# A change to a kernel

A Trainium2 kernel in raw Bass. Each change is traced through the code before it is run; then its result is given, and at the end why.

## The inputs

From the reference program:

~~~python
kernel_name = 'mk_adaln_attn_ffn_d1_seqx_r8_0cfcb1'
~~~

The reference program's inputs, by name, type and shape:

~~~text
x: float32 [8, 128, 128]
cond_1024: float32 [8, 128]
L0_cond_Wx: float32 [128, 128]
L0_cond_Wh: float32 [128, 128]
L0_cond_b: float32 [128]
L0_attn_latent_w: float32 [128, 36]
L0_attn_latent_b: float32 [36]
L0_attn_Wd_w: float32 [16, 128, 36]
L0_attn_Wd_b: float32 [16, 36]
L0_attn_out_w: float32 [576, 128]
L0_attn_out_b: float32 [128]
L0_cond2_conv_b: float32 [128]
L0_cond2_Wp: float32 [128, 128]
L0_cond2_bp: float32 [128]
L0_cond2_Ws: float32 [128, 64]
L0_cond2_bs: float32 [64]
L0_cond2_A_log: float32 [64]
L0_cond2_dt_log: float32 [64]
L0_cond2_Wo: float32 [64, 128]
L0_cond2_bo: float32 [128]
L0_ffn_Wqkv: float32 [6, 128, 3072]
L0_ffn_q_scale: float32 [6, 64]
L0_ffn_k_scale: float32 [6, 64]
L0_ffn_Wo: float32 [6, 1024, 128]
L0_ffn_ln_g: float32 [6, 128]
L0_ffn_ln_b: float32 [6, 128]
L0_ffn_W1: float32 [6, 128, 682]
L0_ffn_b1: float32 [6, 682]
L0_ffn_W2: float32 [6, 341, 128]
L0_ffn_b2: float32 [6, 128]
~~~

## The kernel

This version passes the check below. Parts that the changes do not touch are left out, as marked.

~~~python
from contextlib import ExitStack
import concourse.bass as bass
import numpy as np
from concourse import mybir
ALU = mybir.AluOpType
ACT = mybir.ActivationFunctionType
AX_X = mybir.AxisListType.X
F32 = mybir.dt.float32
BF16 = mybir.dt.bfloat16
F32R = mybir.dt.float32r
I32 = mybir.dt.int32
P = 128
NB = 8
T = 128
D = 128
MASKED = -1e30
AH, AL = 16, 36
ODD = 64
SN = 64
DEPTH, FH, FD, WIN = 6, 16, 64, 32
INNER = FH * FD
FI = 341
# ... lines 23 to 29 stand in the diff
TANH_N = (-2.76076847742355e-16, 2.00018790482477e-13, -8.60467152213735e-11, 5.12229709037114e-08,
          1.48572235717979e-05, 6.37261928875436e-04, 4.89352455891786e-03)
TANH_Q = (1.19825839466702e-06, 1.18534705686654e-04, 2.26843463243900e-03, 4.89352518554385e-03)
# ... lines 33 to 35 left out
REST_BANKS_H, REST_BANKS_X = (2, 3), (4, 6)
# ... lines 37 to 42 left out
def constants():
    half = np.arange(0, FD, 2, dtype=np.float32)
    inv_freq = (1.0 / 10000.0 ** (half / FD)).astype(np.float32)
    t = np.arange(T, dtype=np.float32)
    freqs = t[:, None] * inv_freq[None, :]
    base = ((half + 0.4 * FD) / (1.4 * FD)).astype(np.float32)
    power = (t - T // 2) / np.float32(WIN // 2)
# ... lines 50 to 56 stand in the diff
    window = np.where((i < j) | (i > j + WIN), MASKED, 0.0)
    shift = (j == i + 1).astype(np.float32)
    return {
# ... lines 60 to 69 left out
def heads_of(tile, n, d=FD):
    return tile.rearrange("p (h d) -> p h d", d=d)
def program(nc, A, out):
    ctx = ExitStack()
    with ctx:
        def sb(name, shape, dt=F32):
            return ctx.enter_context(nc.sbuf_tensor(name, shape, dt))
        def sem(name):
            return ctx.enter_context(nc.semaphore(name))
        bank = ctx.enter_context(nc.psum_tensor("bank", [P, 8, BANK], F32))
# ... lines 80 to 109 left out
        w1 = sb("w1", [D, 2, 2 * FI])
        b1 = sb("b1", [P, 2, 2 * FI])
# ... lines 112 to 115 left out
        qk_scale = sb("qk_scale", [P, 2, DEPTH, FD])
        rope_l = sb("rope_l", [P, DEPTH, 4, FD])
# ... lines 118 to 120 left out
        X = sb("X", [P, NB, D])
# ... lines 122 to 124 left out
        prob = sb("prob", [P, FH * T])
        probT = sb("probT", [P, FH, T])
        att = sb("att", [P, INNER])
        attT = sb("attT", [P, 8, T])
        qT = sb("qT", [P, 8, T])
# ... lines 130 to 136 stand in the diff
        x1T = sb("x1T", [D, 2, NB - 1 + T])
        gate_z = sb("gate_z", [SN, NB * T + 2])
        gate_zb = gate_z[:, 0:NB * T].rearrange("p (b t) -> p b t", t=T)
# ... lines 140 to 150 left out
        ss = sb("ss", [P, 4, 8])
        rs = sb("rs", [P, 4, 8])
        halfs = sb("halfs", [P, 8])
        eps = sb("eps", [P, 1])
        warm = sb("warm", [P, 2])
        qk = sb("qk", [P, 4, BANK])
        xm = sb("xm", [P, 2, D])
# ... lines 158 to 162 left out
        xnT = sb("xnT", [D, T])
# ... lines 164 to 171 left out
        def own(which, *shape):
            size, at = int(np.prod(shape)), own_at[which]
# ... lines 174 to 215 left out
        ring = nc.dram_tensor('diag_ring', (RING, P, 2, NB, D), F32, kind='Internal').ap()
# ... lines 217 to 290 left out
        warm_ready = sem("warm_ready")
        xs_ready = sem("xs_ready")
        xT_ready = sem("xT_ready")
        xsT_ready = sem("xsT_ready")
        qkv_ready = sem("qkv_ready")
        sq_ready = sem("sq_ready")
# ... lines 297 to 318 stand in the diff
        sh_ready = sem("sh_ready")
        st_link = sem("st_link")
        var_ready = sem("var_ready")
# ... lines 322 to 324 left out
        xnT_copied = sem("xnT_copied")
        hg_ready = sem("hg_ready")
# ... lines 327 to 333 left out
        x_ready = sem("x_ready")
# ... lines 335 to 348 left out
        def value(eng, x):
            return x if isinstance(x, int) else eng.snap(x)
        def place(eng, unit):
            return value(eng, unit % NB), value(eng, unit // NB), value(eng, (unit // NB) % 2)
        def one(tile, n):
            return tile[:, n] if isinstance(n, int) else tile[:, bass.ds(n, 1)].rearrange(
                "p a n -> p (a n)")
# ... lines 356 to 360 left out
        def _(sp):
# ... lines 362 to 371 left out
            for n, name in enumerate(("L0_ffn_q_scale", "L0_ffn_k_scale")):
                sp.dma_start(qk_scale[:, n].rearrange("p l d -> p (l d)"),
                             over_rows(A[name].rearrange("l d -> (l d)"), DEPTH * FD)).then_inc(in_const, 16)
# ... lines 375 to 410 left out
            def send_diagonals_x(step, slot):
                for d in range(2):
                    src = x_part[d][:, step, :] if isinstance(step, int) else x_part[d][:, bass.ds(step, 1), :].rearrange(
                        "p a n -> p (a n)")
                    dst = bass.AP(ring.tensor, (slot * P * 2 + d) * NB * D, [[2 * NB * D + 1, P], [D, NB], [1, 1]])
# ... lines 416 to 454 left out
            for layer in range(2, DEPTH):
                sp.wait_ge(in_w, LAYER_LOADS * layer)
                sp.wait_ge(x_ready, NB * layer)
# ... lines 458 to 462 left out
        def _(pool):
# ... lines 464 to 487 left out
            pool.memset(kv_aug[:], 1.0).then_inc(pool_up, 1)
            pool.wait_ge(in_const, IN_CONST)
# ... lines 490 to 496 stand in the diff
            pool.memset(xsT[:], 0.0)
            pool.memset(decay[:], 1.0).then_inc(pool_up, 1)
            pool.wait_ge(pool_up, 2)
            pool.memset(decay[:, :, 0:1], 0.0)
            for layer in range(DEPTH):
                for n in range(2):
                    pool.tensor_tensor(rope_l[:, layer, 2 * n:2 * n + 2, :], rope[:, 2 * n:2 * n + 2, :],
                                       qk_scale[:, n, layer, :].unsqueeze(1).to_broadcast([P, 2, FD]), ALU.mult)
            pool.wait_ge(cond_ready, 1)
            for k in range(NB):
                pool.tensor_scalar(conv_w[:, k, :], wp[:], condT[:, k:k + 1], None, ALU.mult)
            def triangle(n, src, half, done):
                rows = slice(4 * half, 4 * half + 4)
                pool.tensor_tensor(tri[n][:, rows, :], upto[:].unsqueeze(1).to_broadcast([P, 4, D]),
                                   src[:, rows].unsqueeze(2).to_broadcast([P, 4, D]), ALU.mult).then_inc(done, 1)
            def place_sums_x(half, count):
# ... lines 513 to 515 left out
                pool.tensor_tensor(adds[1][:, rows, :, 1], src,
                                   offset[:, 0:1].unsqueeze(2).to_broadcast([P, 4, D]), ALU.add)
                pool.tensor_scalar(adds[1][:, rows, 0:D - 1, 2], src[:, :, 0:D - 1], -1.0, OFFSET, ALU.mult, ALU.add).then_inc(
                    sum_placed[1], 1)
            def diagonal(n, d, half, values, done):
                rows = slice(4 * half, 4 * half + 4)
                pool.tensor_tensor(diag[n][:, d, rows, :], eye[:].unsqueeze(1).to_broadcast([P, 4, D]),
                                   values.unsqueeze(2).to_broadcast([P, 4, D]), ALU.mult).then_inc(done, 1)
            def minus_h(count):
                pool.wait_ge(guess_placed, count)
                pool.tensor_tensor(adds[0][:, 0:4, 0:D - 1, 2], adds[0][:, 0:4, 0:D - 1, 1],
                                   signs[:, 1:2].unsqueeze(2).to_broadcast([P, 4, D - 1]), ALU.mult).then_inc(minus_placed[0], 1)
# ... lines 528 to 530 left out
            pool.tensor_scalar(minus_eye, eye[:], -1.0, None, ALU.mult).then_inc(rnn_const, 1)
# ... lines 532 to 538 left out
            with pool.Fori(0, T) as t:
                this, two = value(pool, t + 1), value(pool, 2 * t)
# ... lines 541 to 560 left out
            pool.tensor_tensor(x_tok[:], x_tok[:], outb[:].unsqueeze(1).to_broadcast([P, NB, D]),
                               ALU.add).then_inc(pool_up, 1)
            def keep(i, par, new, mid, old, ahead):
                if mid:
                    pool.wait_ge(a_x1, value(pool, i))
                    pool.tensor_copy(one(X1, value(pool, i - 1)), x1s[:, 1 - par, :]).then_inc(a_kept, 1)
            slots(pool, NB, 3, keep)
            def slot(i, par, new, score, mid, old, ahead):
                def link(ins, semaphore, count):
# ... lines 570 to 589 stand in the diff
                def norm():
                    half = place(pool, i - 2)[2]
                    pool.wait_ge(var_ready, i - 1)
                    link(pool.tensor_tensor(rstd[:, 0:1], mv[:, 1:2], eps[:], ALU.add), ln_link, i - 1)
# ... lines 594 to 603 stand in the diff
        @block.scalar
        def _(act):
            act.wait_ge(xT_pe, 2)
            act.copy(xT[:, 0:T, 4:8].rearrange("c t b -> c b t"), heads_of(bank[:, 1, :], 4, T)).then_inc(xT_sb, 1)
            act.wait_ge(bp_pe, 1)
            act.activation(bpc[:], bank[:, 3, 0:1], ACT.Identity, bias=bp[:], scale=1.0).then_inc(bpc_ready, 1)
            def lower_h():
                for n in range(4, 8):
                    ins = act.activation(diag[0][:, 1, n, :], eye[:], ACT.Copy, scale=part[:, 1, n:n + 1])
                ins.then_inc(diag_lower_h[1], 1)
            def triangle_mid():
                for n in (2, 3):
                    ins = act.activation(tri[0][:, n, :], upto[:], ACT.Copy, scale=h_now[:, n:n + 1])
                ins.then_inc(tri_h_mid, 1)
            def take_sums_x(half, count):
                sums_ = bank[:, SUM_BANKS_X[half], :]
                act.wait_ge(sum_ready[1], count)
                act.activation(guess_x[:, 4 * half:4 * half + 4, 1:], sums_.rearrange("p (n k) -> p n k", k=D),
                               ACT.Identity, bias=offset[:, 1:2], scale=1.0).then_inc(guessed, 1)
                act.activation(bank[:, REST_BANKS_X[half], :], sums_, ACT.Identity, bias=offset[:, 0:1],
                               scale=-1.0).then_inc(less_guess, 1)
            def place_guess_h(half, count):
                act.wait_ge(sum_ready[0], count)
                act.activation(adds[0][:, 4 * half:4 * half + 4, :, 1], bank[:, half, :].rearrange("p (n k) -> p n k", k=D),
                               ACT.Identity, bias=offset[:, 0:1], scale=1.0).then_inc(guess_placed, 1)
            def less_guess_of_h():
                act.activation(bank[:, REST_BANKS_H[1], :], bank[:, 1, :], ACT.Identity, bias=offset[:, 1:2],
                               scale=-1.0).then_inc(less_guess_h, 1)
            def place_minus_h():
                act.activation(adds[0][:, 4:8, 0:D - 1, 2],
                               bank[:, 1, :].rearrange("p (n k) -> p n k", k=D)[:, :, 0:D - 1], ACT.Identity,
                               bias=offset[:, 1:2], scale=-1.0).then_inc(minus_placed[1], 1)
# ... lines 636 to 654 left out
            with act.Fori(0, T) as t:
                this, two = value(act, t + 1), value(act, 2 * t)
# ... lines 657 to 675 left out
            def latent(i, par, new, mid, old, ahead):
                i = value(act, i)
                four = value(act, 4 * i)
                two = value(act, 2 * i)
                def exp(n, sub):
                    act.wait_ge(a_sub, sub)
                    act.activation(prob[:, 1024 * n:1024 * n + 1024], prob[:, 1024 * n:1024 * n + 1024], ACT.Exp,
                                   scale=float(D // AH) ** -0.5).then_inc(a_exp, 1)
                def probs(c):
                    act.wait_ge(a_pT, four + (c - 3))
                    act.copy(probT[:, 4 * c:4 * c + 4, :], heads_of(bank[:, 4 + c % 2, :], 4, T)).then_inc(a_pTe, 1)
                if new:
                    act.wait_ge(a_kv, i + 1)
                    act.activation(kvT[:, par, :], bank[0:ODD + AL, 7, 0:T], ACT.Identity, bias=latb[:],
                                   scale=1.0).then_inc(a_kvT, 1)
                if mid:
                    exp(1, two)
                if new:
                    act.wait_ge(a_kn, i + 1)
                    act.copy(kv_aug[:, par, 0:AL], bank[:, 7, T:T + AL]).then_inc(a_kna, 1)
# ... lines 696 to 698 left out
                if old:
                    act.wait_ge(a_x1T, i - 1)
                    act.copy(x1T[:, par, NB - 1:], bank[:, 1, 0:T]).then_inc(a_x1Te, 1)
# ... lines 702 to 706 left out
                if old:
# ... lines 708 to 711 left out
                    act.activation(one(gate_c, b), bank[SN:2 * SN, 0, 0:T], ACT.Tanh, bias=bpc[SN:2 * SN, :],
                                   scale=1.0).then_inc(g_pre, 1)
                if mid:
                    act.wait_ge(a_zT, two - 1)
                    act.copy(attT[:, 0:3, :], heads_of(bank[:, 4, 0:3 * T], 3, T)).then_inc(a_zTe, 1)
                    act.wait_ge(a_zT, two)
                    act.copy(attT[:, 3, :], bank[:, 5, 0:T])
                    act.copy(attT[0:64, 4, :], bank[0:64, 5, T:2 * T]).then_inc(a_zTe, 1)
# ... lines 720 to 725 left out
            act.activation(gate_e[:], gate_e[:], ACT.Exp, scale=-1.0).then_inc(g_a, 1)
            act.wait_ge(g_a, 2)
            act.activation(gate_e[:], gate_e[:], ACT.Ln, bias=1.0).then_inc(g_a, 1)
            def bring(unit, par):
                act.wait_ge(x_ready, unit + 1)
                act.copy(xs[:, par, :], one(X, place(act, unit)[0])).then_inc(xs_ready, 1)
            def shifted(unit, par):
                act.wait_ge(xT_ready, unit + 1)
                act.copy(xsT[0:64, par, :], bank[0:64, 4, 0:T])
                act.copy(xsT[64:128, par, 1:T], bank[64:128, 4, 0:T - 1]).then_inc(xsT_ready, 1)
            def slot(i, par, new, score, mid, old, ahead):
                i = value(act, i)
                four = value(act, 4 * i)
                two = value(act, 2 * i)
                def square(c):
                    act.wait_ge(qkv_ready, value(act, 6 * i) + (c + 1))
                    if c >= 2 or score:
                        act.wait_ge(ss_ready, four + (c - 1))
                    act.activation(sq[:, c % 2, :], bank[:, c % 2, :], ACT.Square).then_inc(sq_ready, 1)
# ... lines 745 to 769 stand in the diff
                    layer = place(act, i - 3)[1]
# ... lines 771 to 815 stand in the diff
            act.wait_ge(warm_ready, 1)
            slots(act, UNITS, 4, slot)
        @block.vector
        def _(dve):
# ... lines 820 to 822 left out
            dve.tensor_copy(xT[:, 0:T, 0:4].rearrange("c t b -> c b t"), heads_of(bank[:, 0, :], 4, T)).then_inc(xT_sb, 1)
# ... lines 824 to 833 left out
            for link in (2, 3):
                dve.memset(fix_keep[:, :, :, link:10:3], 1.0)
# ... lines 836 to 848 left out
            def open_step(this):
                dve.wait_ge(h_made, this)
                dve.tensor_copy(h_now[:], h_own).then_inc(h_static, 1)
                dve.tensor_tensor(tri[0][:, 0:2, :], upto[:].unsqueeze(1).to_broadcast([P, 2, D]),
                                  h_own[:, 0:2].unsqueeze(2).to_broadcast([P, 2, D]), ALU.mult).then_inc(tri_h_first, 1)
                n_u = upper(part[:, 0, :], h_own)
                after(n_u)
                dve.tensor_tensor(part[:, 1, :], h_own, part[:, 0, :], ALU.subtract).then_inc(split_h, 1)
            def difference_h(half, count):
                sums_ = bank[:, half, :].rearrange("p (n k) -> p n k", k=D)
                dst = bank[:, REST_BANKS_H[half], :].rearrange("p (n k) -> p n k", k=D)
# ... lines 860 to 862 left out
                dve.scalar_tensor_tensor(out=dst[:, :, 1:], in0=sums_[:, :, 0:D - 1], scalar=-OFFSET, in1=placed[:, :, 1:],
                                         op0=ALU.add, op1=ALU.subtract).then_inc(diff_ready, 1)
# ... lines 865 to 872 left out
            def tanh():
# ... lines 874 to 898 left out
                num, den = f_guess[:, :, 1, 3], f_guess[:, :, 2, 3]
# ... lines 900 to 952 left out
            with dve.Fori(0, T // UNROLL) as turn:
                count[0] = 0
                dve.sem_clear(rnn_op)
                for u in range(UNROLL):
                    t = UNROLL * turn + u
                    this, two = value(dve, t + 1), value(dve, 2 * t)
# ... lines 959 to 978 left out
            def maxima(n, ready, done_max, done_sub, count):
                scores = bank[:, 2:4, :].rearrange("p a (h t) -> p (a h) t", t=T)
                dve.wait_ge(ready, count + 1)
                dve.tensor_reduce(mx[:, n, :], scores, AX_X, ALU.max).then_inc(done_max, 1)
                dve.wait_ge(done_max, count + 1)
                dve.tensor_tensor(prob[:, 1024 * n:1024 * n + 1024].rearrange("p (h t) -> p h t", t=T), scores,
                                  mx[:, n, :].unsqueeze(2).to_broadcast([P, 8, T]), ALU.subtract).then_inc(done_sub, 1)
            def latent(i, par, new, mid, old, ahead):
                i = value(dve, i)
                if new:
                    for c in (0, 1):
                        dve.wait_ge(a_q, 2 * i + (c + 1))
                        dve.tensor_tensor(qT[0:ODD + AL, 4 * c:4 * c + 4, :], heads_of(bank[0:ODD + AL, c, :], 4, T),
                                          wdb[:, 4 * c:4 * c + 4].unsqueeze(2).to_broadcast([ODD + AL, 4, T]),
                                          ALU.add).then_inc(a_qT, 1)
                    maxima(0, a_s, a_mx, a_sub, 2 * i)
                if mid:
                    for c in (0, 1):
                        y = bank[:, 6 + c, 0:8 * (AL + 1)].rearrange("p (h d) -> p h d", d=AL + 1)
                        rd = rden[:, 8 * c:8 * c + 8]
                        dve.wait_ge(a_pv, 2 * i + (c - 1))
                        dve.reciprocal(rd, y[:, :, AL]).then_inc(a_rd, 1)
                        dve.wait_ge(a_rd, 2 * i + (c - 1))
                        dve.tensor_tensor(att[:, 8 * c * AL:8 * (c + 1) * AL].rearrange("p (h d) -> p h d", d=AL),
                                          y[:, :, 0:AL], rd.unsqueeze(2).to_broadcast([P, 8, AL]),
                                          ALU.mult).then_inc(a_norm, 1)
                if new:
                    maxima(1, a_s, a_mx, a_sub, 2 * i + 1)
                if mid:
# ... lines 1008 to 1011 left out
                    dve.tensor_tensor(x1s[:, 1 - par, :], bank[:, 6, 0:D], one(x_tok, j), ALU.add).then_inc(a_x1, 1)
# ... lines 1013 to 1016 left out
            def link(ins):
                last[0] += 1
                ins.then_inc(g_v, 1)
                dve.wait_ge(g_v, last[0])
            dve.wait_ge(g_a, 1)
            link(dve.tensor_scalar(gate_z[:], gate_z[:], 0.0, None, ALU.max))
            dve.wait_ge(g_a, 3)
            link(dve.tensor_tensor(gate_z[:], gate_z[:], gate_e[:], ALU.add))
            rate, dt = gate_z[:, NB * T:NB * T + 1], gate_z[:, NB * T + 1:NB * T + 2]
            link(dve.tensor_scalar(small[:, 0:1], rate, dt, None, ALU.mult))
            link(dve.tensor_scalar(small[:, 1:2], small[:, 0:1], -1.0, 1.0, ALU.mult, ALU.add))
            dve.tensor_scalar(decay[:], decay[:], small[:, 1:2], None, ALU.mult)
            flat_u = gate_u[:].rearrange("p b t -> p (b t)")
            link(dve.scalar_tensor_tensor(out=gate_e[:, 0:NB * T], in0=gate_z[:, 0:NB * T], scalar=dt, in1=flat_u,
                                          op0=ALU.mult, op1=ALU.mult))
            link(dve.tensor_tensor_scan(flat_u, decay[:].rearrange("p b t -> p (b t)"), gate_e[:, 0:NB * T], 0.0,
                                        ALU.mult, ALU.add))
            link(dve.tensor_tensor(gate_c[:], gate_c[:], gate_u[:], ALU.mult))
            dve.tensor_copy(small[:, 2:3], small[:, 1:2]).then_inc(g_y, 1)
            for c in (0, 1):
                dve.wait_ge(g_out, c + 1)
                dve.tensor_tensor(X[:, 4 * c:4 * c + 4, :], heads_of(bank[:, c, :], 4, D),
                                  bo2[:].unsqueeze(1).to_broadcast([P, 4, D]), ALU.add).then_inc(x_ready, NB // 2)
            def slot(i, par, new, score, mid, old, ahead):
                i = value(dve, i)
# ... lines 1042 to 1100 stand in the diff
                    both = value(dve, i - 1)
# ... lines 1102 to 1111 stand in the diff
                    dve.tensor_scalar(xn[:, 64:128], bank[:, 6, 0:64], mv[:, 0:1], rstd[:, 1:2], ALU.subtract,
                                      ALU.mult).then_inc(xn_ready, 1)
            slots(dve, UNITS, 4, slot)
            dve.wait_ge(a_kept, NB)
            dve.wait_ge(x_ready, NB + UNITS)
            dve.tensor_tensor(o_fin[:], X[:], X1[:], ALU.add).then_inc(fin_ready, 1)
        @block.tensor
        def _(pe):
# ... lines 1120 to 1127 left out
            def times(dst, n, w, d, a, b):
                return pe.matmul(dst, w_part[:, n, w], diag[n][:, d, a:b, :].rearrange("p n k -> p (n k)"),
# ... lines 1130 to 1142 left out
            def rests_x(half, count, landed):
                a, b = 4 * half, 4 * half + 4
                at = bank[:, REST_BANKS_X[half], :]
# ... lines 1146 to 1167 left out
            with pe.Fori(0, T) as t:
                this, two = value(pe, t + 1), value(pe, 2 * t)
# ... lines 1170 to 1198 left out
            def transposed(dst, src, cols, n, done):
                for m in range(n):
                    ins = pe.transpose(dst[:, m * T:(m + 1) * T], src[:, cols + m * P:cols + (m + 1) * P], eye[:])
                ins.then_inc(done, 1)
            def prob_block(h):
                return 1024 * (h // 8) + 512 * (h % 2) + P * (h % 8 // 2)
            def probs_transposed(c, done):
                for m in range(4):
                    at = prob_block(4 * c + m)
                    ins = pe.transpose(bank[:, 4 + c % 2, m * T:(m + 1) * T], prob[:, at:at + P], eye[:])
                ins.then_inc(done, 1)
# ... lines 1210 to 1212 left out
            def scores(n, q, k, width, done):
# ... lines 1214 to 1219 left out
            def latent(i, par, new, mid, old, ahead):
                later = not isinstance(i, int) or i >= 3
                i = value(pe, i)
                four = value(pe, 4 * i)
                two = value(pe, 2 * i)
                def probs(c):
                    pe.wait_ge(a_exp, two + (c // 2 - 1))
                    if c >= 2:
                        pe.wait_ge(a_pTe, four + (c - 5))
                    elif old:
                        pe.wait_ge(a_zTe, two + (c - 3))
                    probs_transposed(c, a_pT)
                def all_scores(n):
                    if n == 1 or mid:
                        pe.wait_ge(a_sub, two + n)
                    mask(0)
                    pe.wait_ge(a_qT, two + (n + 1))
                    scores(n, qT, lambda rows, m: kvT[rows, par, :], AL, a_s)
# ... lines 1238 to 1288 left out
                if mid:
                    pe.wait_ge(a_norm, two)
                    transposed(bank[:, 4, :], att, 0, 3, a_zT)
                    pe.transpose(bank[:, 5, 0:T], att[:, 384:512], eye[:])
                    pe.transpose(bank[0:64, 5, T:2 * T], att[:, 512:576], eye[:]).then_inc(a_zT, 1)
                if mid:
                    pe.wait_ge(a_zTe, two)
# ... lines 1296 to 1315 left out
            def turn(unit, par):
                pe.wait_ge(xs_ready, unit + 1)
                pe.transpose(bank[:, 4, 0:T], xs[:, par, :], eye[:]).then_inc(xT_ready, 1)
            def slot(i, par, new, score, mid, old, ahead):
                first = isinstance(i, int) and i <= 3
                i = value(pe, i)
                four = value(pe, 4 * i)
                two = value(pe, 2 * i)
                if new:
                    _, layer, half = place(pe, i)
                    pe.wait_ge(in_w, LAYER_LOADS * layer + LAYER_LOADS)
                    w = one(qkv_w, half)
                    pe.wait_ge(xsT_ready, i + 1)
                def project(c):
                    at = (0, INNER, BANK, INNER + BANK, 2 * INNER, 2 * INNER + BANK)[c]
                    if c >= 2:
                        pe.wait_ge(rot_ready, four + (c - 1))
                    elif score:
                        pe.wait_ge(v_ready, two + (c - 1))
                    pe.matmul(bank[:, c % 2, :], xsT[:, par, :], w[:, at:at + BANK], start=True,
# ... lines 1336 to 1396 stand in the diff
                        ins = pe.matmul(bank[:, 6, 0:D], attT[:, m, :], wo_j[:, :, m, :].rearrange("p a n -> p (a n)"),
                                        start=(m == 0), stop=(m == 7))
                    ins.then_inc(o_ready, 1)
# ... lines 1400 to 1411 left out
                if old:
                    half_k = place(pe, i - 3)[2]
                    w1_k, w2_k = one(w1, half_k), w2[:, bass.ds(half_k, 1)]
# ... lines 1415 to 1473 stand in the diff
_INS = ["x", "cond_1024", "L0_cond_Wx", "L0_cond_Wh", "L0_cond_b", "L0_attn_latent_w", "L0_attn_latent_b",
        "L0_attn_Wd_w", "L0_attn_Wd_b", "L0_attn_out_w", "L0_attn_out_b", "L0_cond2_conv_b", "L0_cond2_Wp",
        "L0_cond2_bp", "L0_cond2_Ws", "L0_cond2_bs", "L0_cond2_A_log", "L0_cond2_dt_log", "L0_cond2_Wo",
# ... lines 1477 to 1492 left out
~~~

## The check

Each version is built for the chip and then run in the instruction-level simulator with its race detector on. The run must end, and the outputs must be finite and agree with the reference within bounds. A version can fail by a data race, a semaphore race, a deadlock, NaN or inf, wrong values, a read of memory that it has not written, or a refusal by the build. The simulator fills memory that was never written with NaN and refuses most reads of bytes that still belong to an earlier tile.

## Change 1, to the kernel above

~~~diff
--- before.py
+++ after.py
@@ -23,7 +23,7 @@
 FI_CUTS = [(0, 128), (128, 256), (256, FI)]
 HALF = FD // 2
 UNITS = DEPTH * NB
-PV_CUTS = [(0, 6), (6, 11), (11, 16)]
+SCORE_SCALE = 8.0
 BANK = 512
 TANH_CLAMP = 7.99881172180175781
 SMALL_SQ = float(np.float32(0.0004) * np.float32(0.0004))
@@ -50,7 +50,7 @@
     scale = (base[None, :] ** power[:, None]).astype(np.float32)
     cos, sin = np.cos(freqs), np.sin(freqs)
     rot = [np.concatenate(a, 1) for a in (
-        (cos * scale, cos * scale), (sin * scale, -sin * scale),
+        (SCORE_SCALE * cos * scale, SCORE_SCALE * cos * scale), (SCORE_SCALE * sin * scale, -SCORE_SCALE * sin * scale),
         (cos / scale, cos / scale), (sin / scale, -sin / scale))]
     i, j = np.arange(T)[:, None], np.arange(T)[None, :]
     causal = np.where(i >= j, 0.0, MASKED)
@@ -130,7 +130,9 @@
         kT = sb("kT", [P, 8, T])
         mx = sb("mx", [P, 2, 8])
         rden = sb("rden", [P, FH])
-        v_aug = sb("v_aug", [P, 2, FH, FD + 1])
+        less_mx = sb("less_mx", [P, 2, 8])
+        den = sb("den", [P, 2, 8])
+        v_tok = sb("v_tok", [P, 2, FH, FD])
         kvT = sb("kvT", [ODD + AL, 2, T])
         kv_aug = sb("kv_aug", [P, 2, AL + 1])
         x1s = sb("x1s", [P, 2, D])
@@ -297,22 +299,24 @@
         rot_ready = sem("rot_ready")
         ss_ready = sem("ss_ready")
         rot_sum = sem("rot_sum")
+        rs_ready = sem("rs_ready")
         ln_link = sem("ln_link")
         qk_ready = sem("qk_ready")
         v_ready = sem("v_ready")
-        qkT_ready = sem("qkT_ready")
-        qkT_copied = sem("qkT_copied")
+        qkT_ready = [sem("qT_ready"), sem("kT_ready")]
+        qkT_copied = [sem("qT_copied"), sem("kT_copied")]
         s_ready = sem("s_ready")
         s_max = sem("s_max")
+        s_less = sem("s_less")
         s_sub = sem("s_sub")
-        s_exp = sem("s_exp")
-        pT_ready = sem("pT_ready")
-        pT_copied = sem("pT_copied")
-        pv_ready = sem("pv_ready")
-        pv_den = sem("pv_den")
-        att_ready = sem("att_ready")
-        attT_ready = sem("attT_ready")
-        attT_copied = sem("attT_copied")
+        s_exp = [sem("s_exp%d" % n) for n in range(2)]
+        s_den = sem("s_den")
+        s_rden = [sem("s_rden%d" % n) for n in range(2)]
+        p_ready = sem("p_ready")
+        pT_ready = [sem("pT_ready%d" % n) for n in range(2)]
+        pT_copied = [sem("pT_copied%d" % n) for n in range(2)]
+        attT_ready = [sem("attT_ready%d" % n) for n in range(2)]
+        attT_copied = [sem("attT_copied%d" % n) for n in range(2)]
         o_ready = sem("o_ready")
         xm_ready = sem("xm_ready")
         xmb_ready = sem("xmb_ready")
@@ -490,7 +494,6 @@
             pool.tensor_copy(masks[:], masks32[:])
             pool.wait_ge(in_x, 64)
             pool.tensor_copy(eye16[:], eye[:])
-            pool.memset(v_aug[:], 1.0)
             pool.memset(halfs[:], -0.5)
             pool.memset(eps[:], 1e-5)
             pool.memset(x1T[:], 0.0)
@@ -570,20 +573,22 @@
                     ins.then_inc(semaphore, 1)
                     pool.wait_ge(semaphore, count)
                 i = value(pool, i)
-                def chunk(c):
+                def rotated(c):
                     pool.wait_ge(rot_ready, four + (c + 1))
                     if score:
-                        pool.wait_ge(qkT_ready, four + (c - 3))
+                        pool.wait_ge(qkT_ready[c % 2], value(pool, 2 * i + (c // 2 - 1)))
                     o, c_, s_ = (r.rearrange("p (h s d) -> p h s d", s=2, d=HALF)
                                  for r in (qk[:, c, :], rot_c[:, c % 2, :], rot_s[:, c % 2, :]))
                     pool.tensor_tensor(o, c_, s_[:, :, ::-1, :], ALU.add).then_inc(rot_sum, 1)
+                def unit_length(c):
+                    eight = value(pool, 8 * i)
                     heads_summed = value(pool, four + (c + 1))
                     pool.wait_ge(pool_up, 1)
                     pool.wait_ge(ss_ready, heads_summed)
-                    link(pool.tensor_scalar(rs[:, c, :], ss[:, c, :], 1e-24, None, ALU.max),
-                         rot_sum, twelve + (3 * c + 2))
+                    link(pool.tensor_scalar(rs[:, c, :], ss[:, c, :], 1e-24, None, ALU.max), rs_ready, eight + (2 * c + 1))
                     link(pool.tensor_tensor(rs[:, c, :], rs[:, c, :], halfs[:, 0:8], ALU.pow),
-                         rot_sum, twelve + (3 * c + 3))
+                         rs_ready, eight + (2 * c + 2))
+                    pool.wait_ge(rot_sum, four + (c + 1))
                     pool.tensor_tensor(heads_of(qk[:, c, :], 8), heads_of(qk[:, c, :], 8),
                                        rs[:, c, :].unsqueeze(2).to_broadcast([P, 8, FD]),
                                        ALU.mult).then_inc(qk_ready, 1)
@@ -594,10 +599,10 @@
                     pool.tensor_tensor(rstd[:, 1:2], rstd[:, 0:1], halfs[:, 0:1], ALU.pow).then_inc(rstd_ready, 1)
                     pool.tensor_tensor(xmb[:, par, :], xm[:, par, :], one(b2, half), ALU.add).then_inc(xmb_ready, 1)
                 if new:
-                    twelve = value(pool, 12 * i)
                     four = value(pool, 4 * i)
                     for c in range(4):
-                        chunk(c)
+                        rotated(c)
+                        unit_length(c)
                 if mid:
                     norm()
             slots(pool, UNITS, 4, slot)
@@ -745,25 +750,38 @@
                 def values(c):
                     act.wait_ge(qkv_ready, value(act, 6 * i) + (c + 5))
                     if mid:
-                        act.wait_ge(pv_ready, 3 * i - 3)
-                    act.copy(v_aug[:, par, 8 * c:8 * c + 8, 0:FD], heads_of(bank[:, c, :], 8)).then_inc(v_ready, 1)
-                def exp(n, sub):
-                    act.wait_ge(s_sub, sub)
-                    act.activation(prob[:, 1024 * n:1024 * n + 1024], prob[:, 1024 * n:1024 * n + 1024], ACT.Exp,
-                                   scale=8.0).then_inc(s_exp, 1)
+                        act.wait_ge(attT_ready[c], i - 1)
+                    act.copy(v_tok[:, par, 8 * c:8 * c + 8, :], heads_of(bank[:, c, :], 8)).then_inc(v_ready, 1)
                 def probs(c):
-                    act.wait_ge(pT_ready, four + (c - 7))
-                    act.copy(probT[:, 4 * c:4 * c + 4, :], heads_of(bank[:, 4 + c % 2, :], 4, T)).then_inc(pT_copied, 1)
+                    act.wait_ge(pT_ready[c % 2], two + (c // 2 - 3))
+                    act.copy(probT[:, 4 * c:4 * c + 4, :], heads_of(bank[:, 4 + c % 2, :], 4, T)).then_inc(
+                        pT_copied[c % 2], 1)
                 def turned(c):
-                    act.wait_ge(qkT_ready, four + (c - 3))
+                    act.wait_ge(qkT_ready[c % 2], two + (c // 2 - 1))
                     dst = (qT, kT)[c % 2]
                     h = 4 * (c // 2)
-                    act.copy(dst[:, h:h + 4, :], heads_of(bank[:, 4 + c % 2, :], 4, T)).then_inc(qkT_copied, 1)
+                    act.copy(dst[:, h:h + 4, :], heads_of(bank[:, 4 + c % 2, :], 4, T)).then_inc(qkT_copied[c % 2], 1)
+                def exp_of_rows():
+                    act.wait_ge(s_sub, i)
+                    act.activation(prob[:, 0:1024], prob[:, 0:1024], ACT.Exp).then_inc(s_exp[0], 1)
+                def exp_of_heads():
+                    act.wait_ge(s_less, i)
+                    for h in range(8):
+                        at = (h % 4) * T
+                        ins = act.activation(prob[:, 1024 + h * T:1024 + (h + 1) * T], bank[:, 2 + h // 4, at:at + T],
+                                             ACT.Exp, bias=less_mx[:, 1, h:h + 1], scale=1.0,
+                                             accum_out=den[:, 1, h:h + 1])
+                    ins.then_inc(s_exp[1], 1)
+                def attended(c):
+                    act.wait_ge(attT_ready[c], i - 1)
+                    act.copy(attT[:, 4 * c:4 * c + 4, :], heads_of(bank[:, 4 + c, :], 4, T)).then_inc(attT_copied[c], 1)
                 if new:
                     square(0)
                 if score:
+                    turned(1)
                     turned(0)
-                    turned(1)
+                if ahead:
+                    bring(i + 1, 1 - par)
                 if new:
                     square(1)
                 if old:
@@ -771,45 +789,44 @@
                     act.wait_ge(xnT_ready, i - 2)
                     act.activation(xnT[:], bank[:, 6, 0:T], ACT.Identity, scale=ln_g[:, bass.ds(layer, 1)],
                                    bias=ln_b[:, bass.ds(layer, 1)]).then_inc(xnT_copied, 1)
+                act.wait_ge(warm_ready, two + 1)
+                act.activation(warm[:, 1:2], warm[:, 0:1], ACT.Gelu).then_inc(warm_ready, 1)
                 if mid:
                     probs(0)
                     probs(1)
-                    exp(1, two - 2)
-                if score:
-                    turned(2)
-                    turned(3)
                 if new:
                     square(2)
-                if mid:
-                    probs(2)
-                    probs(3)
-                if score:
-                    exp(0, two - 1)
-                if new:
-                    square(3)
-                act.wait_ge(warm_ready, two + 1)
-                act.activation(warm[:, 1:2], warm[:, 0:1], ACT.Gelu).then_inc(warm_ready, 1)
-                if new:
-                    values(0)
                 if old:
                     act.wait_ge(gate_ready, i - 2)
                     act.activation(gate_g[:], gate_in[:], ACT.Gelu).then_inc(gelu_ready, 1)
+                if score:
+                    turned(3)
+                    turned(2)
+                act.wait_ge(warm_ready, two + 2)
+                act.activation(warm[:, 1:2], warm[:, 0:1], ACT.Exp).then_inc(warm_ready, 1)
+                if mid:
+                    probs(3)
+                if new:
+                    square(3)
+                if mid:
+                    probs(2)
+                if score:
+                    exp_of_rows()
+                if mid:
+                    attended(1)
+                    attended(0)
+                if new:
+                    values(0)
                 if ahead:
-                    bring(i + 1, 1 - par)
-                if mid:
-                    for c in (0, 1):
-                        act.wait_ge(attT_ready, two + (c - 3))
-                        act.copy(attT[:, 4 * c:4 * c + 4, :], heads_of(bank[:, 4 + c, :], 4, T)).then_inc(attT_copied, 1)
+                    shifted(i + 1, 1 - par)
                 if old:
                     act.wait_ge(hgT_ready, i - 2)
                     act.copy(hgT[:, 0:2, :], heads_of(bank[:, 7, 0:2 * T], 2, T))
                     act.copy(hgT[0:FI - 256, 2, :], bank[0:FI - 256, 7, 2 * T:3 * T]).then_inc(hgT_copied, 1)
-                if ahead:
-                    shifted(i + 1, 1 - par)
+                if score:
+                    exp_of_heads()
                 if new:
                     values(1)
-                act.wait_ge(warm_ready, two + 2)
-                act.activation(warm[:, 1:2], warm[:, 0:1], ACT.Exp).then_inc(warm_ready, 1)
             bring(0, 0)
             shifted(0, 0)
             act.copy(warm[:], eye[:, 0:2]).then_inc(warm_ready, 1)
@@ -1042,59 +1059,80 @@
                 four = value(dve, 4 * i)
                 if new:
                     layer = place(dve, i)[1]
-                    twelve = value(dve, 12 * i)
                 def rotate(c):
                     head = heads_of(bank[:, c % 2, :], 8)
                     dve.wait_ge(sq_ready, four + (c + 1))
                     if c >= 2 or score:
-                        dve.wait_ge(rot_sum, twelve + (3 * c - 5))
+                        dve.wait_ge(rot_sum, four + (c - 1))
                     for n, dst in ((0, rot_c), (1, rot_s)):
                         table = rope_l[:, bass.ds(layer, 1), 2 * (c % 2) + n, :]
                         ins = dve.tensor_tensor(heads_of(dst[:, c % 2, :], 8), head, table.to_broadcast([P, 8, FD]),
                                                 ALU.mult)
                     ins.then_inc(rot_ready, 1)
                     dve.tensor_reduce(ss[:, c, :], heads_of(sq[:, c % 2, :], 8), AX_X, ALU.add).then_inc(ss_ready, 1)
-                def normalise(c):
-                    a, b = PV_CUTS[c]
-                    o = bank[:, 6 + c % 2, 0:(b - a) * (FD + 1)].rearrange("p (h d) -> p h d", d=FD + 1)
-                    rd = rden[:, a:b]
-                    three = 3 * i + (c - 5)
-                    dve.wait_ge(pv_ready, three)
-                    dve.reciprocal(rd, o[:, :, FD]).then_inc(pv_den, 1)
-                    dve.wait_ge(pv_den, three)
-                    dve.tensor_tensor(heads_of(att[:, a * FD:b * FD], b - a), o[:, :, 0:FD],
-                                      rd.unsqueeze(2).to_broadcast([P, b - a, FD]), ALU.mult).then_inc(att_ready, 1)
-                if mid:
-                    maxima(1, s_ready, s_max, s_sub, 2 * i - 3)
+                scores = bank[:, 2:4, :].rearrange("p a (h t) -> p (a h) t", t=T)
+                def rows_of(n):
+                    return prob[:, 1024 * n:1024 * n + 1024].rearrange("p (h t) -> p h t", t=T)
+                def maximum(n, done):
+                    dve.wait_ge(s_ready, two + (n - 1))
+                    dve.tensor_reduce(less_mx[:, n, :], scores, AX_X, ALU.max, negate=True).then_inc(done, 1)
+                def subtract():
+                    dve.wait_ge(s_max, i)
+                    dve.tensor_tensor(rows_of(0), scores, less_mx[:, 0, :].unsqueeze(2).to_broadcast([P, 8, T]),
+                                      ALU.add).then_inc(s_sub, 1)
+                def denominators():
+                    dve.wait_ge(s_exp[0], i)
+                    dve.tensor_reduce(den[:, 0, :], rows_of(0), AX_X, ALU.add).then_inc(s_den, 1)
+                def reciprocals(n):
+                    if n == 0:
+                        dve.wait_ge(s_den, i)
+                    else:
+                        dve.wait_ge(s_exp[1], i)
+                    dve.reciprocal(rden[:, 8 * n:8 * n + 8], den[:, n, :]).then_inc(s_rden[n], 1)
+                def normalise(n):
+                    dve.wait_ge(s_rden[n], i)
+                    dve.tensor_tensor(rows_of(n), rows_of(n),
+                                      rden[:, 8 * n:8 * n + 8].unsqueeze(2).to_broadcast([P, 8, T]),
+                                      ALU.mult).then_inc(p_ready, 1)
+                two = value(dve, 2 * i)
+                if old:
+                    batch_k, _, half_k = place(dve, i - 3)
+                    bias = one(b1, half_k)
+                if mid:
+                    mine = xm[:, par, :]
                 if new:
                     rotate(0)
                     rotate(1)
-                if score:
-                    maxima(0, s_ready, s_max, s_sub, 2 * i - 2)
-                if new:
-                    rotate(2)
-                if mid:
-                    normalise(0)
-                    normalise(1)
-                    normalise(2)
-                if new:
-                    rotate(3)
-                if old:
-                    batch_k, _, half_k = place(dve, i - 3)
-                    bias = one(b1, half_k)
+                if old:
                     count = value(dve, 2 * i - 5)
                     dve.wait_ge(hg_ready, count)
                     dve.tensor_tensor(gate_in[:], bank[:, 7, 0:FI], bias[:, FI:2 * FI], ALU.add).then_inc(gate_ready, 1)
+                if score:
+                    maximum(0, s_max)
+                    subtract()
+                if old:
                     dve.wait_ge(hg_ready, count + 1)
                     dve.tensor_tensor(bank[:, 6, 0:FI], bank[:, 6, 0:FI], bias[:, 0:FI], ALU.add).then_inc(val_ready, 1)
+                if new:
+                    rotate(2)
+                if score:
+                    maximum(1, s_less)
                 if old:
                     dve.wait_ge(val_ready, i - 2)
                     dve.wait_ge(gelu_ready, i - 2)
                     dve.tensor_tensor(hg[:], bank[:, 6, 0:FI], gate_g[:], ALU.mult).then_inc(mul_ready, 1)
-                if mid:
-                    mine = xm[:, par, :]
+                if score:
+                    denominators()
+                if new:
+                    rotate(3)
+                if score:
+                    reciprocals(0)
+                if mid:
                     dve.wait_ge(o_ready, i - 1)
                     dve.tensor_tensor(mine, bank[:, 6, 0:D], one(X, place(dve, i - 2)[0]), ALU.add).then_inc(xm_ready, 1)
+                if score:
+                    normalise(0)
+                if mid:
                     dve.wait_ge(sh_ready, i - 1)
                     dve.bn_stats(stats[:, 0, :], mine[:, 0:64])
                     dve.bn_stats(stats[:, 1, :], bank[:, 6, 0:64]).then_inc(st_link, 1)
@@ -1102,10 +1140,14 @@
                     dve.wait_ge(ones_ready, 1)
                     dve.wait_ge(st_link, both)
                     dve.bn_aggr(mv[:], stats[:].rearrange("p a n -> p (a n)")).then_inc(var_ready, 1)
+                if score:
+                    reciprocals(1)
                 if old:
                     dve.wait_ge(y_ready, i - 2)
                     dve.wait_ge(xmb_ready, i - 2)
                     dve.tensor_tensor(one(X, batch_k), bank[:, 7, 0:D], xmb[:, 1 - par, :], ALU.add).then_inc(x_ready, 1)
+                if score:
+                    normalise(1)
                 if mid:
                     dve.wait_ge(rstd_ready, i - 1)
                     dve.tensor_scalar(xn[:, 0:64], mine[:, 0:64], mv[:, 0:1], rstd[:, 1:2], ALU.subtract, ALU.mult)
@@ -1336,61 +1378,53 @@
                               stop=True).then_inc(qkv_ready, 1)
                 def probs(c):
                     if c % 2 == 0:
-                        pe.wait_ge(s_exp, two + (c // 2 - 3))
+                        pe.wait_ge(p_ready, two + (c // 2 - 3))
                     if score:
-                        pe.wait_ge(qkT_copied, four + (c - 3))
+                        pe.wait_ge(qkT_copied[c % 2], two + (c // 2 - 1))
                     elif c < 2:
-                        pe.wait_ge(attT_copied, two + (c - 5))
+                        pe.wait_ge(attT_copied[c], i - 2)
                     else:
-                        pe.wait_ge(pT_copied, four + (c - 9))
-                    probs_transposed(c, pT_ready)
+                        pe.wait_ge(pT_copied[c % 2], two - 3)
+                    probs_transposed(c, pT_ready[c % 2])
                 def turn_qk(c):
                     pe.wait_ge(qk_ready, four + (c - 3))
-                    if c < 2 and old:
-                        pe.wait_ge(attT_copied, two + (c - 5))
-                    elif c >= 2 and mid:
-                        pe.wait_ge(pT_copied, four + (c - 9))
-                    elif c >= 2 or mid:
-                        pe.wait_ge(qkT_copied, four + (c - 5))
-                    transposed(bank[:, 4 + c % 2, :], qk[:, c, :], 0, 4, qkT_ready)
+                    if c >= 2 and mid:
+                        pe.wait_ge(pT_copied[c % 2], two - 3)
+                    elif c >= 2:
+                        pe.wait_ge(qkT_copied[c % 2], two - 1)
+                    elif old:
+                        pe.wait_ge(attT_copied[c], i - 2)
+                    transposed(bank[:, 4 + c % 2, :], qk[:, c, :], 0, 4, qkT_ready[c % 2])
                 def masked(n):
-                    if n == 1 or mid:
-                        pe.wait_ge(s_sub, two + (n - 2))
+                    if n == 1:
+                        pe.wait_ge(s_sub, i)
+                    elif mid:
+                        pe.wait_ge(s_exp[1], i - 1)
                     mask(1)
                 def all_scores(n):
-                    pe.wait_ge(qkT_copied, four + (2 * n - 2))
+                    for which in range(2):
+                        pe.wait_ge(qkT_copied[which], two + (n - 1))
                     scores(n, qT, lambda rows, m: kT[rows, m, :], FD, s_ready)
                 def values(c):
-                    a, b = PV_CUTS[c]
-                    pe.wait_ge(pT_copied, four + ((b + 3) // 4 - 8))
+                    pe.wait_ge(pT_copied[1 - c], two + (c - 3))
+                    pe.wait_ge(pT_copied[c], two - 2)
+                    pe.wait_ge(v_ready, two - 2)
+                    for m in range(4):
+                        for odd in (0, 1):
+                            h = 8 * c + 2 * m + odd
+                            ins = pe.matmul(bank[64 * odd:64 * odd + 64, 4 + c, m * T:(m + 1) * T], v_tok[:, par, h, :],
+                                            probT[:, h, :], start=True, stop=True)
+                    ins.then_inc(attT_ready[c], 1)
+                def widen(c):
                     if c == 0:
-                        if old:
-                            pe.wait_ge(xnT_copied, i - 2)
-                        pe.wait_ge(v_ready, two - 2)
-                    if c == 1 and not first:
+                        pe.wait_ge(xnT_copied, i - 2)
                         pe.wait_ge(x_ready, i + 5)
-                    if c == 2:
-                        pe.wait_ge(att_ready, 3 * i - 5)
-                    for h in range(a, b):
-                        ins = pe.matmul(bank[:, 6 + c % 2, (h - a) * (FD + 1):(h - a + 1) * (FD + 1)],
-                                        probT[:, h, :], v_aug[:, par, h, :], start=True, stop=True)
-                    ins.then_inc(pv_ready, 1)
-                def widen():
-                    pe.wait_ge(xnT_copied, i - 2)
-                    for c in (0, 1):
-                        if mid:
-                            pe.wait_ge(att_ready, 3 * i + (c - 4))
-                        elif c == 0:
-                            pe.wait_ge(x_ready, i + 5)
-                        pe.matmul(bank[:, 7 - c, 0:FI], xnT[:], w1_k[:, (1 - c) * FI:(2 - c) * FI],
-                                  start=True, stop=True).then_inc(hg_ready, 1)
-                def turn_att(c):
-                    pe.wait_ge(att_ready, 3 * i - 3)
-                    pe.wait_ge(pT_copied, four + (c - 5))
-                    transposed(bank[:, 4 + c, :], att, 512 * c, 4, attT_ready)
+                    pe.matmul(bank[:, 7 - c, 0:FI], xnT[:], w1_k[:, (1 - c) * FI:(2 - c) * FI],
+                              start=True, stop=True).then_inc(hg_ready, 1)
                 def attention_out():
                     wo_j = o_w[:, bass.ds(place(pe, i - 2)[2], 1)]
-                    pe.wait_ge(attT_copied, two - 2)
+                    for c in range(2):
+                        pe.wait_ge(attT_copied[c], i - 1)
                     if old:
                         pe.wait_ge(mul_ready, i - 2)
                     for m in range(8):
@@ -1415,59 +1449,62 @@
                 if new:
                     project(0)
                 if score:
+                    turn_qk(1)
+                if new:
+                    project(1)
+                if score:
                     turn_qk(0)
-                    turn_qk(1)
-                if new:
-                    project(1)
                 if old:
                     pe.wait_ge(xn_ready, i - 2)
                     pe.transpose(bank[:, 6, 0:T], xn[:], eye[:]).then_inc(xnT_ready, 1)
                 if mid:
+                    probs(1)
                     probs(0)
-                    probs(1)
                 if score:
                     masked(0)
                     all_scores(0)
+                if old:
+                    widen(0)
+                if new:
+                    project(2)
+                if old:
+                    widen(1)
+                if score:
+                    turn_qk(3)
                     turn_qk(2)
-                    turn_qk(3)
-                if new:
-                    project(2)
+                if new:
+                    project(3)
+                if mid:
+                    probs(3)
+                if score:
+                    masked(1)
                 if mid:
                     probs(2)
-                    probs(3)
+                if score:
+                    all_scores(1)
+                if mid:
+                    values(1)
                     values(0)
-                    values(1)
-                if new:
-                    project(3)
-                if mid:
-                    values(2)
                 if new:
                     project(4)
                 if old:
-                    widen()
-                if mid:
-                    turn_att(0)
-                    turn_att(1)
-                if new:
-                    project(5)
-                if score:
-                    masked(1)
-                if old:
                     turn_hidden()
+                if ahead:
+                    if mid:
+                        pe.wait_ge(attT_copied[0], i - 1)
+                    elif score:
+                        pe.wait_ge(qkT_copied[0], two)
+                    turn(i + 1, 1 - par)
                 if mid:
                     attention_out()
-                if ahead:
-                    if score and not mid:
-                        pe.wait_ge(qkT_copied, four - 1)
-                    turn(i + 1, 1 - par)
                 if old:
                     narrow()
                 if mid:
                     pe.wait_ge(xm_ready, i - 1)
                     pe.matmul(bank[:, 6, 0:64], shift[:], xm[:, par, 64:128], start=True, stop=True).then_inc(
                         sh_ready, 1)
-                if score:
-                    all_scores(1)
+                if new:
+                    project(5)
             pe.wait_ge(x_ready, NB)
             turn(0, 0)
             slots(pe, UNITS, 4, slot)
~~~

### Trace

1. Hunks in order.
   - Constants: `PV_CUTS` goes. `SCORE_SCALE = 8.0` enters the query rope table.
   - Tiles: `v_aug` becomes `v_tok`; `less_mx` and `den` are new.
   - Semaphores: `qkT_*`, `pT_*`, `attT_*`, `s_exp` are split by parity or half. `p_ready`, `s_den`, `s_rden`, `s_less`, `rs_ready` are new.
   - Pool: the `v_aug` memset goes; `chunk` splits into `rotated` and `unit_length`.
   - ACT: new order, `exp_of_rows`, and `exp_of_heads` and `attended` in banks 2 to 5.
   - DVE: maxima negated, probabilities normalised in `prob`, `rden` over `den`.
   - PE: odd chunks go before even ones; `values` writes transposed attention to banks 4 and 5; `widen` is split in two.

2. Scale. The old `exp` had `scale=8.0` on score minus maximum. Now the query tables carry 8, through `rope_l[:, layer, 0:2]`. `rs` comes from `ss`, the squares of the unrotated bank, so normalisation does not cancel the 8. The mask -1e30 is unscaled but still drives exp to 0. Values agree.

3. Pool counts. `rot_sum` now rises once per chunk, so chunk c of slot i gives 4i+c+1. DVE's `rot_sum, four + (c - 1)` is the chunk two earlier: for slot 1, c=0, it is 3, chunk 2 of slot 0. That matches the buffer parity. `rs_ready` rises twice per chunk: 8i+2c+1 and 8i+2c+2. Both are right, and the final multiply waits on `rot_sum` before touching `qk`.

4. New operands. `less_mx` is written whole by the negated reduce before `subtract` (after `s_max`) or `exp_of_heads` (after `s_less`). `den[:, 0]` comes from the DVE reduce, `den[:, 1]` from eight `accum_out` writes, ended by `s_exp[1]`. `v_tok` is written by ACT for all of 0:FD, so losing the memset of ones leaves nothing unwritten. The matmul outputs at partitions 0 and 64 match column tiles and stay in one bank. These close.

5. Slot predicates. `qkT` counts start at one in slot 1, so `score` starts at i=1. `p_ready` needs `two - 3`, `o_ready` needs i-1: `mid` starts at i=2. `xn_ready, i - 2` starts `old` at i=3. Slot 2 is therefore `mid` but not `old`.

6. Deadlock, for a middle slot. PE `widen(0)` follows `all_scores(0)`, while DVE waits for `hg_ready` before `maximum(0)`; PE's `all_scores(0)` needs only ACT's copies and the previous slot's `s_exp[1]`, so no cycle. `masked(1)` waits `s_sub` i, met by `subtract`. ACT's `exp_of_rows` follows `probs(2)`, and PE's `probs(2)` needs the previous slot's `p_ready`. `project(5)` waits `rot_ready` from `rotate(3)`, which stands behind `s_exp[0]`; that exp is before `values(1)` on ACT. `turn` precedes `narrow` on PE as `shifted` precedes the hidden copy on ACT. No cycle appears.

7. `values` in PE. c=1 first: `pT_copied[0] >= two - 2` and `pT_copied[1] >= two - 2`, both chunks of both parities copied, so bank 5 and all `probT` are ready. c=0 follows on the same queue. Closed.

8. Reads of `prob` by PE. The wait is
   `if c % 2 == 0: pe.wait_ge(p_ready, two + (c // 2 - 3))`.
   The order is now `probs(1)`, `probs(0)`, and later `probs(3)`, `probs(2)`. Does an odd chunk then read before any wait on `p_ready`? `normalise(n)` in slot i gives 2i-1 and 2i; the waits 2i-3 and 2i-2 in the next slot are the right numbers but sit on the even chunk, issued second. `probs(1)` reads `prob_block(4..7)` = 256, 768, 384, 896, all in the first half, which `normalise(0)` rewrites in place.

9. Does another wait cover `probs(1)` for i >= 3? Before it PE has `pe.wait_ge(xn_ready, i - 2)`. That increment belongs to DVE's last instruction of slot i-1, after `normalise(1)`; the Trainium skill describes the VectorE queue as strict FIFO, with each operation's pipe emptied before the next. So the middle and the last slots are ordered.

10. `probs(3)` in slot 2: PE has already passed `project(2)`, which waits `rot_ready >= 8+1 = 9`, DVE's `rotate(0)` of slot 2. That stands behind slot 1's `normalise(1)`. Covered.

11. `probs(1)` in slot 2, where `old` is false. Waits ahead of it on PE in this slot, besides `in_w` and `xsT_ready`, which reach no later DVE work:
   - `project(0)`: `v_ready >= 3`; `project(1)`: `v_ready >= 4`.
   - `turn_qk(1)`: `qk_ready >= 6`; `turn_qk(0)`: `qk_ready >= 5`.
   - `probs(1)` itself: `qkT_copied[1] >= 3`.
   `v_ready` 4 is ACT's `values(1)` of slot 1, after `exp_of_heads`, which needs `s_less` 1, i.e. `maximum(1)`. Its `qkv_ready` 12 needs `project(5)` and `rot_ready` 8, i.e. `rotate(3)` of slot 1. DVE slot 1 then still has `reciprocals(0)` and `normalise(0)` behind `rotate(3)`. `qk_ready` 6 is Pool's chunk 1 of slot 1, which reaches only earlier DVE work. `qkT_copied[1]` 3 is ACT's `turned(1)` of slot 2, after `square(0)`, whose `ss_ready` is 8-1 = 7: the reduce of chunk 2 in slot 1, earlier still.

12. So the furthest DVE point any chain reaches is `rotate(3)` of slot 1 (its reduce not even included). `normalise(0)` writes `prob[:, 0:1024]` on DVE while PE's transposes of slot 2 may read 256:1024 of it. `p_ready >= 1` comes only afterwards, before `probs(0)`.

13. Remaining places. Banks 2 and 3 are kept by `s_exp[1]` and `s_sub`; `prob` half 0 is rewritten by `subtract` only after `s_ready`, behind PE's transposes. `attT`, bank 4 for `turn` and bank 6 for `widen(1)` are ordered by `attT_copied`, `attT_ready`, `qkT_copied[0]` and `xnT_copied`.

14. Forecast: the read of `prob` by `probs(1)` in slot 2 against `normalise(0)` of slot 1 has no ordering edge, on any schedule. Timing may put the values right, yet a detector that works from semaphore order should report it before outputs are compared. Nothing hangs earlier. A data race is expected.

Verdict before the run: it fails with a data race (chance of passing: 9 in 100).

### Result

The version failed with a data race.

~~~text
RaceCondition: Single-core race (core 0)
READ(prob) without proper synchronization with prior op WRITE(prob) which is DVE instruction #5915, but this READ is only synchronized with DVE instructions through #5912.
Prior Instruction I-2618 : DVE TensorTensor wait:S[s_rden0]>=1 out=[dt.float32@prob_set:[[2048, 128], [1, 1024]]] in=[dt.float32@prob_set:[[2048, 128], [1, 1024]], dt.float32@rden_set:[[16, 128], [1, 8], [0, 128]]] op=AluOpType.mult  update:S[p_ready]++1
Current Instruction I-4273 :  PE Matmult wait:S[kT_copied]>=3 out=[dt.float32@bank_set+2560:[[4096, 128], [1, 128]]] in=[dt.float32@eye_set:[[128, 128], [1, 128]], dt.float32@prob_set+256:[[2048, 128], [1, 128]]] start_tensor_calc=True stop_tensor_calc=True is_transpose=True tile_size=(128, 128) tile_position=(0, 0) 
~~~

## Trying a fix

Steps 8, 11 and 12 found this: the PE read at `prob_set+256`, waiting only for `kT_copied` 3, is `probs(1)` of slot 2; DVE #5915 is `normalise(0)`. The guard `c % 2 == 0` must move to the odd chunk, issued first, for both pairs.

~~~diff
--- before.py
+++ after.py
@@ -1378,5 +1378,5 @@
                               stop=True).then_inc(qkv_ready, 1)
                 def probs(c):
-                    if c % 2 == 0:
+                    if c % 2 == 1:
                         pe.wait_ge(p_ready, two + (c // 2 - 3))
                     if score:
~~~

Now `probs(1)` waits for `p_ready` 2i-3 and `probs(3)` for 2i-2, and the even chunks follow on the same queue. Both counts come from slot i-1 on DVE, before any slot i work that PE could owe it, so no cycle arises; only `masked(1)` now falls behind the second wait. The remaining risk is a second race that the first one hid, in the left-out lines or the reordered banks. Chance of passing: 85 in 100.

The patched version passed the check.

The pass bears out the diagnosis: chunks 1 and 3 now carry the waits for their halves, and no second fault showed; the patched version was not run on a chip. The patch cures the fault and keeps the change's order. "Only `masked(1)` now falls behind the second wait" is false: `probs(3)` does too. Neither gives up an overlap, since steps 9 and 10 already order both behind `normalise(1)`. By the same steps the guard did not have to move for the second pair; only the wait on `probs(1)` removes the reported race. Issuing the even chunks first would also mend it, but takes back that reordering.

## Why change 1 failed

The rule, from the message and the code: a PE read of DVE's write needs a semaphore chain that reaches that write or a later compute instruction or drain in DVE's queue. Before the change the same condition stood over `s_exp`, but the even chunk went first, and its wait covered the odd one.

The Trainium skill's architecture page says that engines synchronise only through semaphores, so a chip could transpose unnormalised probabilities; not run.

The trace in hindsight. The forecast was right, by the true cause. Steps 8, 11 and 12 decided it; step 12's limit, `rotate(3)` without its reduce, is the message's #5912.

Step 9 overstates: "each operation's pipe emptied before the next". The VectorE page says that an operation that is not held starts earlier, and that the drain is no data-visibility fence. Its conclusion for slots from 3 on agrees with the message, which counts DVE in queue order ("through #5912"), but the failing run stopped in slot 2 and did not test it. Step 12's `256:1024` is too wide: the four blocks of step 8 leave out 512:768.

Step 5 rests on the left-out `slots`; the printed `s_rden0` 1 and `kT_copied` 3 agree with it. The patched version's pass settles, for the simulator, the doubts about deadlock, scale, banks 2 to 5 and `attT`. No second fault was named.

To carry over. When chunks are reordered, check each wait placed under a condition on the chunk index: the chunk that carries it must still be issued first, unless another wait orders the earlier chunks in every slot, including the early slots where some waits are absent.
